# A change to a kernel

A Trainium2 kernel in Tile. Each change is traced through the code before it is run; then its result is given, and at the end why.

## The inputs

From the reference program:

~~~python
kernel_name = 'mk_gps_d1_gnn_r8_0d03de'
~~~

The reference program's inputs, by name, type and shape:

~~~text
x: float32 [6250, 256]
src: int32 [100000]
dst: int32 [100000]
L0_gnn_W1: float32 [256, 256]
L0_gnn_b1: float32 [256]
L0_gnn_W2: float32 [256, 256]
L0_gnn_b2: float32 [256]
L0_mix_kln_weight: float32 [8, 1, 32]
L0_mix_kln_bias: float32 [8, 1, 32]
L0_mix_vln_weight: float32 [8, 1, 32]
L0_mix_vln_bias: float32 [8, 1, 32]
L0_ffn_gate_w: float32 [256, 8]
L0_ffn_gate_b: float32 [8]
L0_ffn_w1: float32 [8, 256, 1024]
L0_ffn_b1: float32 [8, 1024]
L0_ffn_w2: float32 [8, 1024, 256]
L0_ffn_b2: float32 [8, 256]
~~~

## The kernel

This version passes the check below. Parts that the changes do not touch are left out, as marked.

~~~python
from contextlib import ExitStack
import concourse.bass as bass
import concourse.tile as tile
from concourse import mybir
from concourse._compat import with_exitstack
F32 = mybir.dt.float32
BF16 = mybir.dt.bfloat16
F32R = mybir.dt.float32r
I32 = mybir.dt.int32
AF = mybir.ActivationFunctionType
OP = mybir.AluOpType
AX = mybir.AxisListType
ET = mybir.EngineType
P = 128
N = 6250
D = 256
NT = 49
LAST = N - (NT - 1) * P
G = 7
NG = NT // G
DZ = 2 * D
DW = DZ + 2
E_N = 100000
KTOP = 1 << 30
SR, SG = 98, 8
SW = SG * P
REM = E_N - (SR - 1) * SW
PSRC = 54 * P
PAD = 224.0
NB = NT
J0 = 24
JP = J0 // 2
NC = JP + 1
GT = 9
GE = GT * P
NW = NB * NC
BW = 256
NK = (NW + P) // P
NKB = -(-NK * P // NC)
SRT = (SR + 2) * SW
NSC = (E_N + P - 1) // P
AW = D + 2
RW = 2 * D + 2
NOV = (NT + 1) * P
H, HC = 8, 32
NE, F = 8, 1024
FC = F // P
CAP = 977
SLOTS = NE * CAP
CT = (CAP + P - 1) // P
CLAST = CAP - (CT - 1) * P
EPS = 1e-5
NZ = 16
MIX = 0.6
NR = 3
FMAX = 3.4028234663852886e38
def rows(t):
    return P if t < NT - 1 else LAST
@with_exitstack
def gnn_mix_moe_kernel(ctx: ExitStack, tc: tile.TileContext, x, src, dst, w1t, b1g, w2t, b2g,
                       kw, kb, vw, vb, gate_w, gate_b, fw1, fb1, fw2, fb2, out):
    nc = tc.nc
    dram = ctx.enter_context(tc.tile_pool(name="dram", bufs=1, space=bass.MemoryType.DRAM))
    z_d = dram.tile([NT * P, DZ], F32, name="z_d")
    srt_d = dram.tile([SRT], I32, name="srt_d")
    half_d = dram.tile([SR * SW // BW, BW], F32, name="half_d")
    low_d = dram.tile([NKB * NC], I32, name="low_d")
    st_d = dram.tile([64 * NC, 1], I32, name="st_d")
    ovf_d = dram.tile([NOV, AW], F32, name="ovf_d")
    buf_d = dram.tile([SLOTS + NT * P, RW], F32, name="buf_d")
    const = ctx.enter_context(tc.tile_pool(name="const", bufs=1))
    jp = const.tile([P, P], I32, name="jp")
    nc.gpsimd.iota(jp, pattern=[[1, P]], base=0, channel_multiplier=-1)
    ident = const.tile([P, P], F32, name="ident")
    nc.vector.tensor_scalar(ident, jp, 0.0, None, op0=OP.is_equal)
    before = const.tile([P, P], BF16, name="before")
    nc.vector.tensor_scalar(before, jp, 0.0, None, op0=OP.is_gt)
    minus = const.tile([P, P], F32R, name="minus")
    nc.vector.tensor_scalar(minus, ident, -1.0, None, op0=OP.mult)
    ones_b = const.tile([P, P], BF16, name="ones_b")
    nc.vector.memset(ones_b, 1.0)
    ones_f = const.tile([P, P], F32, name="ones_f")
    nc.vector.memset(ones_f, 1.0)
    iot = const.tile([P, 2 * P], I32, name="iot")
    nc.gpsimd.iota(iot, pattern=[[1, 2 * P]], base=0, channel_multiplier=0)
    lane = const.tile([P, P], F32, name="lane")
    nc.vector.tensor_copy(lane, iot[:, :P])
    rev = const.tile([P, NE], F32, name="rev")
    nc.vector.tensor_scalar(rev, iot[:, :NE], -1.0, float(NE), op0=OP.mult, op1=OP.add)
    tok_i = const.tile([P, NT], I32, name="tok_i")
    nc.gpsimd.iota(tok_i, pattern=[[P, NT]], base=SLOTS, channel_multiplier=1)
    tok = const.tile([P, NT], F32, name="tok")
    nc.vector.tensor_copy(tok, tok_i)
    num = const.tile([P, NT], F32, name="num")
    nc.vector.tensor_scalar(num, tok, -float(SLOTS), None, op0=OP.add)
    eps = const.tile([P, 1], F32, name="eps")
    nc.vector.memset(eps, EPS)
    mv1 = const.tile([P, NT, 2], F32, name="mv1")
    rs1 = const.tile([P, NT], F32, name="rs1")
    nm1 = const.tile([P, NT], F32, name="nm1")
    st_r = const.tile([1, NW + 1], I32, name="st_r")
    nscan = const.tile([1, 1], I32, name="nscan")
    gw = const.tile([P, 2, NE], F32, name="gw")
    gb = const.tile([P, NE], F32, name="gb")
    fb1_s = const.tile([P, NE * FC], F32, name="fb1_s")
    wc = const.tile([P, 2, D], F32, name="wc")
    bias = const.tile([P, D], F32, name="bias")
    kwc = const.tile([P, 2], F32, name="kwc")
    kbc = const.tile([P, 2], F32, name="kbc")
    vwr = const.tile([P, D], F32, name="vwr")
    vbr = const.tile([P, D], F32, name="vbr")
    zs_ = ExitStack()
    z_p = zs_.enter_context(tc.tile_pool(name="z", bufs=1))
    z_s = z_p.tile([P, J0, DW], F32R, name="z_s")
    def load_x(t, t0, n):
        full = n if t0 + n < NT else n - 1
        if full < n:
            nc.vector.memset(t[:, n - 1, :], 0.0)
        if full:
            nc.sync.dma_start(t[:, :full, :],
                              x[t0 * P:(t0 + full) * P, :].rearrange("(t p) d -> p t d", p=P))
        if full < n:
            nc.sync.dma_start(t[:LAST, n - 1, :], x[(NT - 1) * P:, :])
    with tc.tile_pool(name="early", bufs=1) as ep, tc.tile_pool(name="work", bufs=2) as wp, \
            tc.tile_pool(name="eps", bufs=1, space=bass.MemoryType.PSUM) as pp:
        s_i = ep.tile([SR, SW], I32, name="s_i")
        d_i = ep.tile([SR, SW], I32, name="d_i")
# ... lines 128 to 132 left out
        w2s = ep.tile([P, 2, D], F32, name="w2s")
# ... lines 134 to 136 left out
        bias2 = ep.tile([P, D], F32, name="bias2")
# ... lines 138 to 145 left out
        nc.scalar.dma_start(fb1_s, fb1)
        zero = ep.tile([P, RW], F32, name="zero")
        nc.gpsimd.memset(zero, 0.0)
        nc.gpsimd.memset(zero[:, RW - 1:], float(NT * P))
        nz = SLOTS // P
        nc.scalar.dma_start(buf_d[:nz * P, :].rearrange("(t p) d -> p t d", p=P),
                            zero[:, None, :].to_broadcast([P, nz, RW]))
        nc.scalar.dma_start(buf_d[nz * P:SLOTS, :], zero[:SLOTS - nz * P, :])
        nc.scalar.dma_start(ovf_d.rearrange("(t p) d -> p t d", p=P),
                            zero[:, None, :AW].to_broadcast([P, NT + 1, AW]))
        padk = ep.tile([2, SW], F32, name="padk")
# ... lines 157 to 159 left out
        kx = ep.tile([SR, SW], F32, name="kx")
        ky = ep.tile([SR, SW], F32, name="ky")
# ... lines 162 to 167 left out
        less_mean = ep.tile([P, P], F32, name="less_mean")
# ... lines 169 to 172 left out
        vu = ep.tile([P, G * 2, P + 1], F32, name="vu")
        nc.gpsimd.memset(vu[:, :, P:], 1.0)
        vh = vu[:, :, :P].rearrange("p k (h e) -> p k h e", e=HC)
        pS = pp.tile([P, 2, P + 2], F32, name="pS")
        xs, us = [], []
        def finish(g, u):
            nc.scalar.activation(vu[:, :, :P], u, AF.Square)
            hs = [P, G * 2, P // HC]
            sd = wp.tile(hs, F32, name="sd")
# ... lines 182 to 190 left out
        def mixer():
            for g in range(NG):
                gs = slice(g * G, (g + 1) * G)
                for n in range(len(xs), min(g + 3, NG)):
                    xs.append(wp.tile([P, G, D], F32, name="xg", bufs=3))
                    load_x(xs[n], n * G, G)
                xg = xs[g]
                st6 = wp.tile([P, G, 6], F32, name="st6")
# ... lines 199 to 206 left out
                u = ep.tile([P, G * 2, P], F32, name="u", bufs=2)
                for t in range(G):
# ... lines 209 to 212 left out
                    zr = z_s[:, tt, :] if tt < J0 else wp.tile([P, DW], F32R, name="zr", bufs=3)
                    xn = wp.tile([P, D], F32, name="xn")
                    nc.scalar.activation(xn, xg[:, t, :], AF.Identity, scale=rs1[:, tt:tt + 1],
                                         bias=nm1[:, tt:tt + 1])
                    pT = pp.tile([P, 2, P], F32, name="pT")
                    for c in range(2):
                        nc.tensor.transpose(pT[:, c, :], xn[:, c * P:(c + 1) * P], ident)
                    xT = wp.tile([P, 2, P], F32, name="xT")
                    nc.scalar.copy(xT, pT)
                    pz = pp.tile([P, D], F32, name="pz", bufs=2)
# ... lines 223 to 228 left out
                    pu = pp.tile([P, 2, P], F32, name="pz", bufs=2)
# ... lines 230 to 238 left out
        def tick():
            nonlocal due
            due += MIX
            while due >= 1:
                due -= 1
                next(pieces, None)
        cur, oth = kx, ky
        HS = SW // 2
        halves = (slice(0, HS), slice(HS, SW))
        def pairs(a, b, j, mirror=False):
            a = a.rearrange("r (m q) -> r m q", q=2 * j)
            b = b.rearrange("r (m q) -> r m q", q=2 * j)
            lo, hi = a[:, :, :j], a[:, :, j:]
            if mirror:
                hi = hi[:, :, ::-1]
            nc.vector.tensor_tensor(b[:, :, :j], lo, hi, op=OP.min)
            nc.vector.tensor_tensor(b[:, :, j:], lo, hi, op=OP.max)
        def step(j, mirror=False):
            nonlocal cur, oth
            pairs(cur, oth, j, mirror)
            cur, oth = oth, cur
            tick()
        def last_steps():
            nonlocal cur, oth
            for hf in halves:
                a, b = cur, oth
                for j in (4, 2, 1):
                    pairs(a[:, hf], b[:, hf], j)
                    a, b = b, a
                tick()
            cur, oth = oth, cur
# ... lines 270 to 274 left out
        def class_starts():
# ... lines 276 to 279 left out
            heads = wp.tile([SR, SR, SW // BW], F32, name="heads", bufs=1)
# ... lines 281 to 283 left out
            pf = pp.tile([P, SG, P], F32, name="pn")
            pf = pf.rearrange("p g r -> p (g r)")[:, :nq]
            nc.tensor.matmul(pf, ones_f[:SR, :], heads.rearrange("r a g -> r (a g)"), start=True, stop=True)
            below = wp.tile([P, NK, nq], BF16, name="below", bufs=1)
            nc.vector.tensor_tensor(below, pf[:, None, :].to_broadcast([P, NK, nq]),
                                    lowk[:, :, None].to_broadcast([P, NK, nq]), op=OP.is_lt)
            blk = wp.tile([P, 2, NK], F32, name="blk", bufs=1)
# ... lines 291 to 293 left out
            bi = wp.tile([P, 2, NK], I32, name="bi", bufs=1)
            nc.vector.tensor_copy(bi[:, 0, :], blk[:, 0, :])
            nc.vector.tensor_scalar(bi[:, 1, :], blk[:, 1, :], float(na), None, op0=OP.add)
            at = wp.tile([P, 2, NK], F32, name="at", bufs=1)
            for h in range(2):
                kb = wp.tile([P, NK, BW], F32, name="kb", bufs=1)
# ... lines 300 to 306 left out
            st_i = wp.tile([P, NK], I32, name="st_i", bufs=1)
# ... lines 308 to 311 left out
            size = wp.tile([1, NB, NC], F32, name="size", bufs=1)
            nc.vector.tensor_tensor(size.rearrange("o b c -> o (b c)"), st_r[:, 1:], st_r[:, :NW], op=OP.subtract)
            nc.vector.tensor_scalar(size[:, :, NC - 1:], size[:, :, NC - 1:], float(P - GE), None, op0=OP.add)
            most = wp.tile([1, 1], F32, name="most", bufs=1)
            nc.vector.tensor_reduce(most, size.rearrange("o b c -> o (b c)"), AX.X, OP.max)
            nc.vector.tensor_scalar(nscan, most, float(P), float(NSC), op0=OP.is_gt, op1=OP.mult)
        low_i = ep.tile([NKB, NC], I32, name="low_i")
        nc.gpsimd.iota(low_i, pattern=[[1, NC]], base=0, channel_multiplier=32)
        nc.vector.tensor_scalar(low_i, low_i, 15, KTOP, op0=OP.logical_shift_left, op1=OP.bitwise_or)
        nc.sync.dma_start(low_d.rearrange("(b c) -> b c", c=NC), low_i)
        lowk = ep.tile([P, NK], F32, name="lowk")
        nc.sync.dma_start(lowk.bitcast(I32), low_d[:NK * P].rearrange("(p k) -> p k", k=NK))
        for q in range(1, 8):
            B = 1 << q
            h = B // 2
            pn = pp.tile([P, SG, P], F32, name="pn")
            pr = pp.tile([P, SG, P], F32, name="pr")
# ... lines 329 to 334 left out
            c, o = (ep.tile([P, SG, SR], F32, name=f"c{i}") for i in range(2))
            low = wp.tile([P, SG, 64], F32, name="low", bufs=1)
# ... lines 337 to 379 left out
            pt = pp.tile([P, SG, P], F32, name="pn")
            lo = wp.tile([SR, SG, P // 2], F32, name="lo", bufs=1)
# ... lines 382 to 400 left out
        for _ in pieces:
            pass
        nc.vector.tensor_add(bias, bias, bias2)
        for c in range(2):
            cs = slice(c * P, (c + 1) * P)
            kwc1, kbc1 = kwc[:, c:c + 1], kbc[:, c:c + 1]
            su = ep.tile([P, P], F32, name="su")
            nc.vector.tensor_scalar(su, ones_f, pS[:, c, P:P + 1], None, op0=OP.mult)
            psr = pp.tile([P, P], F32, name="pz", bufs=2)
            nc.tensor.matmul(psr, su, ident, start=True, stop=True)
            a = ep.tile([P, P], F32, name=f"a{c}")
# ... lines 412 to 414 left out
            k1 = ep.tile([P, 2], F32, name=f"k1{c}")
# ... lines 416 to 424 left out
        for r0, r1 in ((0, 96), (96, SR)):
            nc.sync.dma_start(srt_d[r0 * SW:r1 * SW].rearrange("(r w) -> r w", w=SW), cur.bitcast(I32)[r0:r1])
    def add_rows(ps, lhsT, z, first, last):
        nc.tensor.matmul(ps[:, :AW], lhsT, z[:, D:], start=first, stop=False, skip_group_check=True)
        nc.tensor.matmul(ps[:, :D], lhsT, z[:, :D], start=False, stop=last, skip_group_check=True)
    nit = nc.values_load(nscan[0:1, 0:1], min_val=0, max_val=NSC,
                         skip_runtime_bounds_check_because="zero or NSC by its arithmetic")
    with tc.tile_pool(name="over", bufs=1) as op, \
            tc.tile_pool(name="ops", bufs=1, space=bass.MemoryType.PSUM) as pp:
        own = op.tile([P, 1], I32, name="own")
        nc.gpsimd.iota(own, pattern=[[0, 1]], base=NT * P, channel_multiplier=1)
        ownf = op.tile([P, 1], F32, name="ownf")
        nc.vector.tensor_copy(ownf, own)
        rank = op.tile([P, 1], F32, name="rank")
        nc.vector.tensor_scalar(rank, ownf, -float(NT * P), None, op0=OP.add)
        with tc.For_i(0, nit) as i:
            key = op.tile([P, 1], I32, name="key")
            nc.sync.dma_start(key, srt_d[bass.ds(i * P, P)].rearrange("(p o) -> p o", o=1))
            ngb = op.tile([P, 1], I32, name="ngb")
            nc.vector.tensor_scalar(ngb, key, 7, (1 << 13) - 1, op0=OP.logical_shift_right, op1=OP.bitwise_and)
            bk = op.tile([P, 1], I32, name="bk")
            nc.vector.tensor_scalar(bk, key, 20, 63, op0=OP.logical_shift_right, op1=OP.bitwise_and)
            sr = op.tile([P, 1], I32, name="sr")
            nc.vector.tensor_scalar(sr, key, P - 1, None, op0=OP.bitwise_and)
            nc.vector.scalar_tensor_tensor(sr, bk, float(P), sr, op0=OP.mult, op1=OP.add)
            cl = op.tile([P, 1], I32, name="cl")
            nc.vector.tensor_scalar(cl, ngb, 8, None, op0=OP.logical_shift_right)
            cf = op.tile([P, 1], F32, name="cf")
            nc.vector.tensor_scalar(cf, cl, float(NC - 1), None, op0=OP.min)
            room = op.tile([P, 1], F32, name="room")
# ... lines 455 to 457 left out
            first = op.tile([P, 1], I32, name="first")
# ... lines 459 to 461 left out
            on = op.tile([P, 1], F32, name="on")
            nc.vector.tensor_tensor(on, room, rank, op=OP.is_le)
            real = op.tile([P, 1], F32, name="real")
            nc.vector.tensor_scalar(real, sr, float(NT * P), None, op0=OP.is_lt)
            nc.vector.tensor_mul(on, on, real)
            tf = op.tile([P, 1], F32, name="tf")
# ... lines 468 to 470 left out
            ti = op.tile([P, 1], I32, name="ti")
            nc.vector.tensor_copy(ti, tf)
            wide = op.tile([P, P], F32, name="wide")
            nc.vector.tensor_scalar(wide, ones_f, tf, None, op0=OP.mult)
            pw = pp.tile([P, P], F32, name="pw")
            nc.tensor.transpose(pw, wide, ident)
            eqo = op.tile([P, P], F32R, name="eqo")
            nc.vector.tensor_scalar(eqo, pw, tf, None, op0=OP.is_equal)
            zo = op.tile([P, DW], F32R, name="zo")
# ... lines 480 to 482 left out
            po = pp.tile([P, AW], F32, name="po")
            add_rows(po, eqo, zo, True, True)
            so = op.tile([P, AW], F32, name="so")
# ... lines 486 to 491 left out
    def expert_weights(e):
        wp = wgt[e % 2]
        w1e = wp.tile([P, 2, F], F32, name="w1e")
        nc.scalar.dma_start(w1e, fw1[e].rearrange("(c p) f -> p c f", p=P))
        w2e = wp.tile([P, FC, D], F32, name="w2e")
        nc.scalar.dma_start(w2e, fw2[e].rearrange("(c p) d -> p c d", p=P))
        b2e = wp.tile([P, D], F32, name="b2e")
        nc.scalar.dma_start(b2e, fb2[e:e + 1, :].to_broadcast([P, D]))
        return w1e, w2e, b2e
    with tc.tile_pool(name="gather", bufs=1) as ap_, tc.tile_pool(name="gwork", bufs=2) as wp, \
            tc.tile_pool(name="gps", bufs=1, space=bass.MemoryType.PSUM) as pp:
        tl_ = ExitStack()
        lane_p = pp.tile([P, 2 * P], F32, name="lane_p")
        nc.vector.tensor_copy(lane_p, iot)
        base = ap_.tile([P, NW], I32, name="base")
        nc.gpsimd.iota(base, pattern=[[32, NB], [1, NC]], base=0, channel_multiplier=0)
        nc.vector.tensor_scalar(base, base, 15, KTOP, op0=OP.logical_shift_left, op1=OP.bitwise_or)
# ... lines 509 to 511 left out
        def windows(b):
            n = batch_of[b]
            i = b - batches[n][0]
            if not i:
                keys[n] = (ap_.tile([P, G, GT], I32, name="kg", bufs=2),
                           ap_.tile([G * NC, P], I32, name="kc", bufs=2))
# ... lines 518 to 524 left out
        def decode(n_):
            b0, nb = batches[n_]
            kg, kc = keys.pop(n_)
            idx = ap_.tile([P, G, GT], I32, name="idx", bufs=2)
            nc.vector.tensor_scalar(idx[:, :nb], kg[:, :nb], 7, (1 << 13) - 1, op0=OP.logical_shift_right,
                                    op1=OP.bitwise_and)
            pk = pp.tile([P, G * NC], F32, name="pc", bufs=2)
            n = nb * NC
            nc.tensor.transpose(pk[:, :n], kc.bitcast(F32)[:n], ident[:n, :n])
            ci = ap_.tile([P, G * NC], I32, name="ci", bufs=2)
            nvl = ap_.tile([P, G * NC], F32, name="nvl", bufs=2)
            sll = ap_.tile([P, G * NC], F32, name="sll", bufs=2)
# ... lines 537 to 542 left out
            sn = ap_.tile([P, G, GT], I32, name="sn", bufs=2)
# ... lines 544 to 547 left out
            lf = ap_.tile([P, G, GT], F32, name="lf", bufs=2)
# ... lines 549 to 555 left out
        for i in range(NZ):
            zt = ap_.tile([P, DW], F32R, name=f"zb{i}")
            nc.gpsimd.memset(zt.bitcast(F32)[:, DZ:], 1.0)
            zb.append(zt)
        def one_hots(b):
            idx, lf, nvl, sll = dec.pop(b)
            on = wp.tile([P, JP, 2 * P], BF16, name="on")
            nc.vector.tensor_tensor(on, lane_p[:, None, :].to_broadcast([P, JP, 2 * P]),
                                    nvl.to_broadcast([P, JP, 2 * P]), op=OP.is_equal)
            od = wp.tile([P, JP, P], BF16, name="od")
            nc.vector.tensor_tensor(od, lane_p[:, None, :P].to_broadcast([P, JP, P]),
                                    sll.to_broadcast([P, JP, P]), op=OP.is_equal)
            og = wp.tile([P, GT, P], F32R, name="og")
            nc.vector.tensor_tensor(og, lane_p[:, None, :P].to_broadcast([P, GT, P]),
                                    lf.to_broadcast([P, GT, P]), op=OP.is_equal)
            return idx, on, od, og
        listed, used = [], [0]
        def gathers():
            while listed and listed[0][0] < used[0] + NZ:
                n, i = listed.pop(0)
                nc.gpsimd.indirect_dma_start(
                    out=zb[n % NZ].bitcast(F32)[:, :DZ], out_offset=None, in_=z_d,
                    in_offset=bass.IndirectOffsetOnAxis(ap=i, axis=0))
        def counts(on, od, j0):
            n = min(4, J0 - j0)
            pc = pp.tile([P, 4, P], F32, name="pc", bufs=2)
            for j in range(j0, j0 + n):
                nc.tensor.matmul(pc[:, j - j0, :], on[:, j // 2, (j % 2) * P:(j % 2 + 1) * P],
                                 od[:, j // 2, :], start=True, stop=True, skip_group_check=True)
            cn = wp.tile([P, 4, P], F32R, name="cn", bufs=3)
            nc.scalar.copy(cn[:, :n, :], pc[:, :n, :])
            return cn
        def transposed(x_, name):
            pT = lp.tile([P, 2, P], F32, name="pT")
            for c in range(2):
                nc.tensor.transpose(pT[:, c, :], x_[:, c * P:(c + 1) * P], ident)
            xT = wp.tile([P, 2, P], F32, name=name)
            nc.scalar.copy(xT, pT)
            return xT
        wgt = [ctx.enter_context(tc.tile_pool(name="wgt0", bufs=1, side="right"))]
        ahead = [expert_weights(0)]
        ebase = ap_.tile([P, NT + 1, NE], F32, name="ebase")
        nc.vector.memset(ebase[:, 0, :], 0.0)
        lp = tl_.enter_context(tc.tile_pool(name="lps", bufs=1, space=bass.MemoryType.PSUM))
# ... lines 600 to 602 left out
        def inputs(b):
            k = group_of[b]
            if b == groups[k][0]:
                tokens[k] = (wp.tile([P, G, RW], F32, name="row", bufs=NR),
                             wp.tile([P, G, 6], F32, name="st6"), wp.tile([P, G, 2], F32, name="mv"))
            t = b - groups[k][0]
            load_x(tokens[k][0][:, t:t + 1, D:2 * D], b, 1)
            ovs[b] = wp.tile([P, AW], F32, name="ov", bufs=3)
            nc.sync.dma_start(ovs[b], ovf_d[b * P:(b + 1) * P, :])
        def place(b):
            k = group_of[b]
            return tokens[k], b - groups[k][0]
        def normed(b):
            (row, _, _), t = place(b)
            xn = wp.tile([P, D], F32, name="xn")
            nc.scalar.activation(xn, row[:, t, D:2 * D], AF.Identity, scale=rs1[:, b:b + 1],
                                 bias=nm1[:, b:b + 1])
            xTs[b] = transposed(xn, "xT")
        def projected(b):
            (row, _, _), t = place(b)
            xt = row[:, t, D:2 * D]
            py = lp.tile([P, D], F32, name="py")
            xT = xTs.pop(b)
            for c in range(2):
                nc.tensor.matmul(py, xT[:, c, :], wc[:, c, :], start=(c == 0), stop=(c == 1))
            nc.vector.tensor_add(xt, xt, bias)
            nc.vector.tensor_add(xt, xt, py)
        def meaned(b, pa):
            (row, st6, mv), t = place(b)
            xt = row[:, t, D:2 * D]
            ov = ovs.pop(b)
            nc.vector.tensor_add(ov, ov, pa)
            rc = wp.tile([P, 1], F32, name="rc", bufs=4)
            nc.vector.tensor_scalar(rc, ov[:, D:D + 1], 1.0, None, op0=OP.max)
            nc.vector.reciprocal(rc, rc)
            nc.vector.scalar_tensor_tensor(xt, ov[:, :D], rc, xt, op0=OP.mult, op1=OP.add)
            nc.vector.bn_stats(st6[:, t, :], xt)
            nc.vector.bn_aggr(mv[:, t, :], st6[:, t, :])
        def gate_pieces(k):
# ... lines 642 to 645 left out
            rs = wp.tile([P, G], F32, name="rs")
            nc.scalar.activation(rs[:, :n], mv[:, :n, 1], AF.Sqrt, bias=eps)
            nc.vector.reciprocal(rs[:, :n], rs[:, :n])
            lgr = lp.tile([P, 3, G * NE], F32, name="lgr")
            lgp = lgr[:, 0, :].rearrange("p (t e) -> p t e", e=NE)
            rkp = lgr[:, 1:, :]
# ... lines 652 to 660 left out
            def work(name, dt=F32):
                return wp.tile([P, G, NE], dt, name=name)[:, :n]
            def small(name, dt=F32):
                return wp.tile([P, G], dt, name=name)[:, :n]
# ... lines 665 to 677 left out
            nc.vector.tensor_tensor(lg, lg, mxb, op=OP.subtract)
# ... lines 679 to 694 left out
            nc.vector.tensor_mul(row[:, :n, RW - 2], prb, kept)
            nc.vector.tensor_copy(row[:, :n, RW - 1], num[:, gs])
            first = small("first")
            nc.vector.tensor_scalar(first, sel, -float(CAP), float(NE * CAP), op0=OP.mult, op1=OP.add)
            sl = small("sl")
            nc.vector.scalar_tensor_tensor(sl, pos, float(CAP - 1), first, op0=OP.min, op1=OP.add)
            nc.vector.tensor_sub(sl, sl, tok[:, gs])
            nc.vector.tensor_mul(sl, sl, kept)
            slot_s = small("slot_s", I32)
            nc.vector.tensor_add(slot_s, sl, tok[:, gs])
            yield
            for t in range(n):
                r = rows(g0 + t)
                st = nc.gpsimd.indirect_dma_start(
                    out=buf_d, out_offset=bass.IndirectOffsetOnAxis(ap=slot_s[:r, t:t + 1], axis=0),
                    in_=row[:r, t, :], in_offset=None)
                tc.declare_no_dep(st.ins, group="dispatch", reason="each token has a row of its own")
                tc.add_to_no_dep_group("dispatch", st.ins)
                yield
            full = n if g0 + n < NT else n - 1
# ... lines 715 to 721 left out
        for b in range(-1, NB):
# ... lines 723 to 742 left out
            pa = pp.tile([P, AW], F32, name="pa", bufs=2)
# ... lines 744 to 775 left out
    with tc.tile_pool(name="wgt1", bufs=1) as w1_, tc.tile_pool(name="ffn", bufs=2) as wp, \
            tc.tile_pool(name="fps", bufs=1, space=bass.MemoryType.PSUM) as pp:
        wgt.append(w1_)
        ahead.append(expert_weights(1))
        for e in range(NE):
            w1e, w2e, b2e = ahead.pop(0)
            bt = wp.tile([P, CT, RW], F32, name="bt")
            r0 = e * CAP
            rl = r0 + (CT - 1) * P
            nc.sync.dma_start(bt[:, :CT - 1, :], buf_d[r0:rl, :].rearrange("(t p) d -> p t d", p=P))
            nc.sync.dma_start(bt[:CLAST, CT - 1, :], buf_d[rl:r0 + CAP, :])
            bT = wp.tile([P, 2, CAP], F32, name="bT")
            for t in range(CT):
                n = P if t < CT - 1 else CLAST
                pT = pp.tile([P, 2, P], F32, name="pT", bufs=2)
                for c in range(2):
                    nc.tensor.transpose(pT[:, c, :n], bt[:n, t, c * P:(c + 1) * P], ident[:n, :n])
                nc.vector.tensor_copy(bT[:, :, t * P:t * P + n], pT[:, :, :n])
            hm = wp.tile([P, FC, CAP], F32, name="hm")
            half = (CAP + 1) // 2
            for f in range(FC):
                for c0, c1 in ((0, half), (half, CAP)):
                    pu = pp.tile([P, half], F32, name="pu", bufs=3)
                    for c in range(2):
                        nc.tensor.matmul(pu[:, :c1 - c0], w1e[:, c, f * P:(f + 1) * P], bT[:, c, c0:c1],
                                         start=(c == 0), stop=(c == 1))
                    nc.scalar.activation(hm[:, f, c0:c1], pu[:, :c1 - c0], AF.Relu,
                                         bias=fb1_s[:, e * FC + f:e * FC + f + 1])
            tki = wp.tile([P, CT], I32, name="tki")
            nc.vector.tensor_copy(tki[:, :CT - 1], bt[:, :CT - 1, RW - 1])
            nc.vector.tensor_copy(tki[:CLAST, CT - 1:], bt[:CLAST, CT - 1:, RW - 1])
            for t in range(CT):
                n = P if t < CT - 1 else CLAST
                pd = pp.tile([P, D], F32, name="pd", bufs=2)
                for f in range(FC):
                    nc.tensor.matmul(pd[:n], hm[:, f, t * P:t * P + n], w2e[:, f, :], start=(f == 0),
                                     stop=(f == FC - 1))
                yt = wp.tile([P, D], F32, name="yt", bufs=3)
                nc.vector.tensor_add(yt[:n], pd[:n], b2e[:n])
                nc.vector.tensor_scalar(yt[:n], yt[:n], bt[:n, t, RW - 2:RW - 1], None, op0=OP.mult)
                lim = wp.tile([P, D], F32, name="lim", bufs=3)
                low = wp.tile([P, D], F32, name="low")
                ok = wp.tile([P, D], I32, name="ok")
                nc.vector.tensor_scalar(lim[:n], yt[:n], FMAX, 1e4, op0=OP.is_gt, op1=OP.mult)
                nc.vector.tensor_scalar(low[:n], yt[:n], -FMAX, 1e4, op0=OP.is_lt, op1=OP.mult)
                nc.vector.tensor_sub(lim[:n], lim[:n], low[:n])
                nc.vector.tensor_scalar(ok[:n], yt[:n], 0.0, 0.0, op0=OP.mult, op1=OP.is_equal)
                nc.vector.copy_predicated(lim[:n], ok[:n], yt[:n])
                nc.vector.tensor_add(lim[:n], lim[:n], bt[:n, t, D:2 * D])
                st = nc.gpsimd.indirect_dma_start(
                    out=out, out_offset=bass.IndirectOffsetOnAxis(ap=tki[:n, t:t + 1], axis=0),
                    in_=lim[:n], in_offset=None, bounds_check=N - 1, oob_is_err=False)
                tc.declare_no_dep(st.ins, group="result", reason="each token has one slot")
                tc.add_to_no_dep_group("result", st.ins)
            if e + 2 < NE:
                ahead.append(expert_weights(e + 2))
_IN = [
# ... lines 833 to 841 left out
_LAY = {
# ... lines 843 to 847 left out
def kernel(**inputs):
# ... lines 849 to 853 left out
    for name, given, lay in _IN:
        a = _np.ascontiguousarray(_LAY[lay](_np.asarray(inputs[given])))
        arrays[f"in_{name}_dram"] = a
        args[name] = nc.dram_tensor(f"in_{name}_dram", a.shape, mybir.dt.from_np(a.dtype),
                                    kind="ExternalInput").ap()
    out = nc.dram_tensor("out_dram", (N, D), F32, kind="ExternalOutput").ap()
# ... lines 860 to 864 left out
~~~

## The check

Each version is built for the chip and then run in the instruction-level simulator with its race detector on. The run must end, and the outputs must be finite and agree with the reference within bounds. A version can fail by a data race, a semaphore race, a deadlock, NaN or inf, wrong values, a read of memory that it has not written, or a refusal by the build. The simulator fills memory that was never written with NaN and refuses most reads of bytes that still belong to an earlier tile. Tile gives a tile its slot at its first write; tiles of one tag take their slots in the order in which the code first writes them, while other ready work may be reordered; a deadlock over slots is found when the kernel is built.

## Change 1, to the kernel above

~~~diff
--- before.py
+++ after.py
@@ -40,17 +40,18 @@
 SRT = (SR + 2) * SW
 NSC = (E_N + P - 1) // P
 AW = D + 2
-RW = 2 * D + 2
+RW = 2 * D + 1
 NOV = (NT + 1) * P
 H, HC = 8, 32
 NE, F = 8, 1024
 FC = F // P
 CAP = 977
-SLOTS = NE * CAP
-CT = (CAP + P - 1) // P
-CLAST = CAP - (CT - 1) * P
+ET_ = -(-CAP // P)
+SP_ = ET_ // 2
+NS = 32
+S0 = 24
 EPS = 1e-5
-NZ = 16
+NZ = 13
 MIX = 0.6
 NR = 3
 FMAX = 3.4028234663852886e38
@@ -67,7 +68,7 @@
     low_d = dram.tile([NKB * NC], I32, name="low_d")
     st_d = dram.tile([64 * NC, 1], I32, name="st_d")
     ovf_d = dram.tile([NOV, AW], F32, name="ovf_d")
-    buf_d = dram.tile([SLOTS + NT * P, RW], F32, name="buf_d")
+    buf_d = dram.tile([(NT + 1) * P, RW], F32, name="buf_d")
     const = ctx.enter_context(tc.tile_pool(name="const", bufs=1))
     jp = const.tile([P, P], I32, name="jp")
     nc.gpsimd.iota(jp, pattern=[[1, P]], base=0, channel_multiplier=-1)
@@ -88,11 +89,21 @@
     rev = const.tile([P, NE], F32, name="rev")
     nc.vector.tensor_scalar(rev, iot[:, :NE], -1.0, float(NE), op0=OP.mult, op1=OP.add)
     tok_i = const.tile([P, NT], I32, name="tok_i")
-    nc.gpsimd.iota(tok_i, pattern=[[P, NT]], base=SLOTS, channel_multiplier=1)
-    tok = const.tile([P, NT], F32, name="tok")
-    nc.vector.tensor_copy(tok, tok_i)
-    num = const.tile([P, NT], F32, name="num")
-    nc.vector.tensor_scalar(num, tok, -float(SLOTS), None, op0=OP.add)
+    nc.gpsimd.iota(tok_i, pattern=[[P, NT]], base=0, channel_multiplier=1)
+    none = const.tile([P, NT], F32, name="none")
+    nc.vector.tensor_scalar(none, tok_i, float(N), 1000.0, op0=OP.is_ge, op1=OP.mult)
+    is_tok = const.tile([P, 1], F32, name="is_tok")
+    nc.vector.tensor_scalar(is_tok, none[:, NT - 1:], 0.0, None, op0=OP.is_equal)
+    prow = const.tile([P, 1], F32, name="prow")
+    nc.vector.tensor_copy(prow, tok_i[:, :1])
+    tnum = const.tile([P, NT], F32, name="tnum")
+    nc.vector.tensor_scalar(tnum, iot[:, :NT], 1.0, None, op0=OP.add)
+    cj = const.tile([P, 2], F32, name="cj")
+    for j in range(2):
+        nc.vector.tensor_scalar(cj[:, j:j + 1], prow, -float(j), None, op0=OP.add)
+    idx_s = const.tile([P, 2 * NS], I32, name="idx_s")
+    tki_s = const.tile([P, 2 * NS], I32, name="tki_s")
+    exp_s = const.tile([1, NS + 1], I32, name="exp_s")
     eps = const.tile([P, 1], F32, name="eps")
     nc.vector.memset(eps, EPS)
     mv1 = const.tile([P, NT, 2], F32, name="mv1")
@@ -102,7 +113,6 @@
     nscan = const.tile([1, 1], I32, name="nscan")
     gw = const.tile([P, 2, NE], F32, name="gw")
     gb = const.tile([P, NE], F32, name="gb")
-    fb1_s = const.tile([P, NE * FC], F32, name="fb1_s")
     wc = const.tile([P, 2, D], F32, name="wc")
     bias = const.tile([P, D], F32, name="bias")
     kwc = const.tile([P, 2], F32, name="kwc")
@@ -143,14 +153,9 @@
         nc.scalar.dma_start(vbr, vb[None, :].to_broadcast([P, D]))
         nc.scalar.dma_start(gw, gate_w.rearrange("(c p) e -> p c e", p=P))
         nc.scalar.dma_start(gb, gate_b[None, :].to_broadcast([P, NE]))
-        nc.scalar.dma_start(fb1_s, fb1)
         zero = ep.tile([P, RW], F32, name="zero")
         nc.gpsimd.memset(zero, 0.0)
-        nc.gpsimd.memset(zero[:, RW - 1:], float(NT * P))
-        nz = SLOTS // P
-        nc.scalar.dma_start(buf_d[:nz * P, :].rearrange("(t p) d -> p t d", p=P),
-                            zero[:, None, :].to_broadcast([P, nz, RW]))
-        nc.scalar.dma_start(buf_d[nz * P:SLOTS, :], zero[:SLOTS - nz * P, :])
+        nc.scalar.dma_start(buf_d[:1, :], zero[:1, :])
         nc.scalar.dma_start(ovf_d.rearrange("(t p) d -> p t d", p=P),
                             zero[:, None, :AW].to_broadcast([P, NT + 1, AW]))
         padk = ep.tile([2, SW], F32, name="padk")
@@ -489,15 +494,16 @@
             nc.gpsimd.indirect_dma_start(out=ovf_d, out_offset=bass.IndirectOffsetOnAxis(ap=ti, axis=0),
                                          in_=so, in_offset=None)
             nc.vector.tensor_scalar(rank, rank, float(P), None, op0=OP.add)
-    def expert_weights(e):
-        wp = wgt[e % 2]
+    def expert_weights(wp, e):
         w1e = wp.tile([P, 2, F], F32, name="w1e")
-        nc.scalar.dma_start(w1e, fw1[e].rearrange("(c p) f -> p c f", p=P))
+        nc.sync.dma_start(w1e, fw1[bass.ds(e, 1)].rearrange("e (c p) f -> p (e c) f", p=P))
         w2e = wp.tile([P, FC, D], F32, name="w2e")
-        nc.scalar.dma_start(w2e, fw2[e].rearrange("(c p) d -> p c d", p=P))
+        nc.sync.dma_start(w2e, fw2[bass.ds(e, 1)].rearrange("e (c p) d -> p (e c) d", p=P))
+        b1e = wp.tile([P, FC], F32, name="b1e")
+        nc.sync.dma_start(b1e, fb1[:, bass.ds(e * FC, FC)])
         b2e = wp.tile([P, D], F32, name="b2e")
-        nc.scalar.dma_start(b2e, fb2[e:e + 1, :].to_broadcast([P, D]))
-        return w1e, w2e, b2e
+        nc.sync.dma_start(b2e, fb2[bass.ds(e, 1), :].to_broadcast([P, D]))
+        return w1e, w2e, b1e, b2e
     with tc.tile_pool(name="gather", bufs=1) as ap_, tc.tile_pool(name="gwork", bufs=2) as wp, \
             tc.tile_pool(name="gps", bufs=1, space=bass.MemoryType.PSUM) as pp:
         tl_ = ExitStack()
@@ -592,14 +598,16 @@
             xT = wp.tile([P, 2, P], F32, name=name)
             nc.scalar.copy(xT, pT)
             return xT
-        wgt = [ctx.enter_context(tc.tile_pool(name="wgt0", bufs=1, side="right"))]
-        ahead = [expert_weights(0)]
-        ebase = ap_.tile([P, NT + 1, NE], F32, name="ebase")
+        weights = {0: expert_weights(ctx.enter_context(tc.tile_pool(name="wgt0", bufs=1, side="right")), 0)}
+        ebase = const.tile([P, NT + 1, NE], F32, name="ebase")
         nc.vector.memset(ebase[:, 0, :], 0.0)
         lp = tl_.enter_context(tc.tile_pool(name="lps", bufs=1, space=bass.MemoryType.PSUM))
         groups = [(g * G, G) for g in range(NG - 1)] + [(NT - 7, 4), (NT - 3, 3)]
         group_of = [k for k, (_, n) in enumerate(groups) for _ in range(n)]
         tokens, ovs, xTs, gate = {}, {}, {}, {}
+        LG = 3 * G * NE
+        places = const.tile([P, 2 * NE * ET_], F32, name="places")
+        nc.vector.memset(places, 0.0)
         def inputs(b):
             k = group_of[b]
             if b == groups[k][0]:
@@ -646,9 +654,9 @@
             rs = wp.tile([P, G], F32, name="rs")
             nc.scalar.activation(rs[:, :n], mv[:, :n, 1], AF.Sqrt, bias=eps)
             nc.vector.reciprocal(rs[:, :n], rs[:, :n])
-            lgr = lp.tile([P, 3, G * NE], F32, name="lgr")
-            lgp = lgr[:, 0, :].rearrange("p (t e) -> p t e", e=NE)
-            rkp = lgr[:, 1:, :]
+            lgr = lp.tile([P, LG + 2 * NE * ET_], F32, name="lgr")
+            lgp = lgr[:, :G * NE].rearrange("p (t e) -> p t e", e=NE)
+            rkp = lgr[:, G * NE:LG].rearrange("p (i c) -> p i c", i=2)
             for t in range(n):
                 nc.vector.tensor_scalar(hn[:, t, :], row[:, t, D:2 * D], mv[:, t, 0:1], rs[:, t:t + 1],
                                         op0=OP.subtract, op1=OP.mult)
@@ -675,6 +683,8 @@
             oh = work("ohe", BF16)
             nc.vector.tensor_tensor(oh, rev[:, None, :].to_broadcast(shape),
                                     sel[:, :, None].to_broadcast(shape), op=OP.is_equal)
+            if g0 + n == NT:
+                nc.vector.tensor_scalar(oh[:, n - 1, :], oh[:, n - 1, :], is_tok, None, op0=OP.mult)
             nc.vector.tensor_tensor(lg, lg, mxb, op=OP.subtract)
             nc.scalar.activation(lg, lg, AF.Exp)
             prb = small("prb")
@@ -692,26 +702,42 @@
             nc.vector.tensor_reduce(pos, pv, AX.X, OP.add)
             kept = small("kept")
             nc.vector.tensor_scalar(kept, pos, float(CAP), None, op0=OP.is_lt)
-            nc.vector.tensor_mul(row[:, :n, RW - 2], prb, kept)
-            nc.vector.tensor_copy(row[:, :n, RW - 1], num[:, gs])
-            first = small("first")
-            nc.vector.tensor_scalar(first, sel, -float(CAP), float(NE * CAP), op0=OP.mult, op1=OP.add)
-            sl = small("sl")
-            nc.vector.scalar_tensor_tensor(sl, pos, float(CAP - 1), first, op0=OP.min, op1=OP.add)
-            nc.vector.tensor_sub(sl, sl, tok[:, gs])
-            nc.vector.tensor_mul(sl, sl, kept)
-            slot_s = small("slot_s", I32)
-            nc.vector.tensor_add(slot_s, sl, tok[:, gs])
+            nc.vector.tensor_mul(row[:, :n, RW - 1], prb, kept)
+            hi = small("hi")
+            nc.vector.tensor_scalar(hi, pos, float(CAP), 1000.0, op0=OP.is_ge, op1=OP.mult)
+            nc.vector.tensor_add(hi, hi, none[:, gs])
+            nc.vector.scalar_tensor_tensor(hi, sel, -float(ET_), hi, op0=OP.mult, op1=OP.add)
+            pi = small("pi", I32)
+            nc.vector.tensor_copy(pi, pos)
+            qi = small("qi", I32)
+            nc.vector.tensor_scalar(qi, pi, 7, None, op0=OP.logical_shift_right)
+            qf = small("qf")
+            nc.vector.tensor_copy(qf, qi)
+            nc.vector.scalar_tensor_tensor(hi, qf, float(NE * ET_), hi, op0=OP.add, op1=OP.add)
+            nc.vector.tensor_scalar(pi, pi, P - 1, None, op0=OP.bitwise_and)
+            lo = small("lo")
+            nc.vector.tensor_copy(lo, pi)
+            full = n if g0 + n < NT else n - 1
+            r0 = (g0 + 1) * P
+            nc.sync.dma_start(buf_d[r0:r0 + full * P, :].rearrange("(t p) d -> p t d", p=P), row[:, :full, :])
+            if full < n:
+                nc.sync.dma_start(buf_d[NT * P:NT * P + LAST, :], row[:LAST, n - 1, :])
             yield
+            pa_ = wp.tile([P, G, P], BF16, name="pa_", bufs=1)[:, :n]
+            nc.vector.tensor_tensor(pa_, lane_p[:, None, :P].to_broadcast([P, n, P]),
+                                    lo[:, :, None].to_broadcast([P, n, P]), op=OP.is_equal)
+            nt = NE * ET_
+            pe_ = wp.tile([P, G, nt], BF16, name="pe_", bufs=1)[:, :n]
+            nc.vector.tensor_tensor(pe_, lane_p[:, None, :nt].to_broadcast([P, n, nt]),
+                                    hi[:, :, None].to_broadcast([P, n, nt]), op=OP.is_equal)
+            pb_ = wp.tile([P, G, 2, nt], BF16, name="pb_", bufs=1)[:, :n]
+            nc.vector.tensor_scalar(pb_[:, :, 0, :], pe_, prow, None, op0=OP.mult)
+            nc.vector.tensor_tensor(pb_[:, :, 1, :], pe_, tnum[:, gs, None].to_broadcast([P, n, nt]), op=OP.mult)
             for t in range(n):
-                r = rows(g0 + t)
-                st = nc.gpsimd.indirect_dma_start(
-                    out=buf_d, out_offset=bass.IndirectOffsetOnAxis(ap=slot_s[:r, t:t + 1], axis=0),
-                    in_=row[:r, t, :], in_offset=None)
-                tc.declare_no_dep(st.ins, group="dispatch", reason="each token has a row of its own")
-                tc.add_to_no_dep_group("dispatch", st.ins)
-                yield
-            full = n if g0 + n < NT else n - 1
+                nc.tensor.matmul(lgr[:, LG:], pa_[:, t, :], pb_[:, t].rearrange("p a c -> p (a c)"), start=(t == 0),
+                                 stop=(t == n - 1), skip_group_check=True)
+            nc.vector.tensor_add(places, places, lgr[:, LG:])
+            yield
             nc.sync.dma_start(out[g0 * P:(g0 + full) * P, :].rearrange("(t p) d -> p t d", p=P),
                               row[:, :full, D:2 * D])
             if full < n:
@@ -773,62 +799,125 @@
                 pass
         tl_.close()
     zs_.close()
-    with tc.tile_pool(name="wgt1", bufs=1) as w1_, tc.tile_pool(name="ffn", bufs=2) as wp, \
-            tc.tile_pool(name="fps", bufs=1, space=bass.MemoryType.PSUM) as pp:
-        wgt.append(w1_)
-        ahead.append(expert_weights(1))
-        for e in range(NE):
-            w1e, w2e, b2e = ahead.pop(0)
-            bt = wp.tile([P, CT, RW], F32, name="bt")
-            r0 = e * CAP
-            rl = r0 + (CT - 1) * P
-            nc.sync.dma_start(bt[:, :CT - 1, :], buf_d[r0:rl, :].rearrange("(t p) d -> p t d", p=P))
-            nc.sync.dma_start(bt[:CLAST, CT - 1, :], buf_d[rl:r0 + CAP, :])
-            bT = wp.tile([P, 2, CAP], F32, name="bT")
-            for t in range(CT):
-                n = P if t < CT - 1 else CLAST
-                pT = pp.tile([P, 2, P], F32, name="pT", bufs=2)
+    with tc.tile_pool(name="table", bufs=1) as tp, tc.tile_pool(name="wgt", bufs=3) as wgt, \
+            tc.tile_pool(name="ffn", bufs=2) as wp, tc.tile_pool(name="fps", bufs=1, space=bass.MemoryType.PSUM) as pp:
+        def row_of(name, n=NE):
+            return tp.tile([P, n], F32, name=name)
+        cnt, cum = row_of("cnt"), row_of("cum")
+        nc.vector.tensor_scalar(cnt, ebase[:, NT, :], float(CAP), float(2 * P - 1), op0=OP.min, op1=OP.add)
+        cni = tp.tile([P, NE], I32, name="cni")
+        nc.vector.tensor_copy(cni, cnt)
+        nc.vector.tensor_scalar(cni, cni, 8, None, op0=OP.logical_shift_right)
+        nc.vector.tensor_copy(cum, cni)
+        nc.vector.tensor_scalar(cum[:, :1], cum[:, :1], 1.0, None, op0=OP.max)
+        for e in range(1, NE):
+            nc.vector.tensor_add(cum[:, e:e + 1], cum[:, e:e + 1], cum[:, e - 1:e])
+        gone = tp.tile([P, NS, NE], F32, name="gone")
+        nc.vector.tensor_tensor(gone, cum[:, None, :].to_broadcast([P, NS, NE]),
+                                lane[:, :NS, None].to_broadcast([P, NS, NE]), op=OP.is_le)
+        exp_f, beg, col = row_of("exp_f", NS), row_of("beg", NS), row_of("col", NS)
+        nc.vector.tensor_reduce(exp_f, gone, AX.X, OP.add)
+        nc.vector.tensor_mul(gone, gone, cum[:, None, :].to_broadcast([P, NS, NE]))
+        nc.vector.tensor_reduce(beg, gone, AX.X, OP.max)
+        nc.vector.tensor_sub(beg, lane[:, :NS], beg)
+        nc.vector.scalar_tensor_tensor(col, exp_f, float(SP_), beg, op0=OP.mult, op1=OP.add)
+        nc.vector.tensor_scalar(col, col, 2.0, None, op0=OP.mult)
+        nc.vector.tensor_scalar(exp_s[:, :NS], exp_f[:1, :], float(NE - 1), None, op0=OP.min)
+        nc.vector.tensor_copy(exp_s[:, NS:], cum[:1, NE - 1:])
+        nt = NE * ET_
+        pick = tp.tile([P, NS, 2], F32, name="pick")
+        nc.vector.tensor_tensor(pick[:nt], col[:nt, :, None].to_broadcast([nt, NS, 2]),
+                                cj[:nt, None, :].to_broadcast([nt, NS, 2]), op=OP.is_equal)
+        plc = tp.tile([P, nt], F32, name="plc")
+        nc.vector.scalar_tensor_tensor(plc, places[:, nt:], float(P), places[:, :nt], op0=OP.mult, op1=OP.add)
+        pT = pp.tile([P, 2, P], F32, name="pT")
+        nc.tensor.transpose(pT[:nt, 0, :], plc, ident)
+        plT = tp.tile([P, P], F32, name="plT")
+        nc.vector.tensor_copy(plT[:nt], pT[:nt, 0, :])
+        nc.tensor.matmul(pT[:, 1, :2 * NS], plT[:nt], pick[:nt].rearrange("p s j -> p (s j)"), start=True, stop=True)
+        nc.vector.tensor_copy(idx_s, pT[:, 1, :2 * NS])
+        nc.vector.tensor_scalar(plT[:, :2 * NS], pT[:, 1, :2 * NS], float(P), float(NT * P), op0=OP.is_lt,
+                                op1=OP.mult)
+        nc.vector.scalar_tensor_tensor(plT[:, :2 * NS], pT[:, 1, :2 * NS], -float(P), plT[:, :2 * NS], op0=OP.add,
+                                       op1=OP.add)
+        nc.vector.tensor_copy(tki_s, plT[:, :2 * NS])
+        bts, bTs, hms, experts = {}, {}, {}, {}
+        def fetch(s, n=4):
+            if s not in experts:
+                _, es = nc.values_load_multi_w_load_instructions(
+                    exp_s[0:1, s:s + n], engines=[ET.SP], min_val=0, max_val=NE - 1,
+                    skip_runtime_bounds_check_because="the number of an expert")
+                experts.update({s + i: e for i, e in enumerate(es)})
+            if s:
+                weights[s] = expert_weights(wgt, experts[s])
+            bts[s] = wp.tile([P, 2, RW], F32, name="bt", bufs=4)
+            for j in range(2):
+                nc.gpsimd.indirect_dma_start(
+                    out=bts[s][:, j, :], out_offset=None, in_=buf_d,
+                    in_offset=bass.IndirectOffsetOnAxis(ap=idx_s[:, 2 * s + j:2 * s + j + 1], axis=0))
+        def turned(s):
+            pT = pp.tile([P, 2, 2, P], F32, name="pB", bufs=2)
+            for j in range(2):
                 for c in range(2):
-                    nc.tensor.transpose(pT[:, c, :n], bt[:n, t, c * P:(c + 1) * P], ident[:n, :n])
-                nc.vector.tensor_copy(bT[:, :, t * P:t * P + n], pT[:, :, :n])
-            hm = wp.tile([P, FC, CAP], F32, name="hm")
-            half = (CAP + 1) // 2
+                    nc.tensor.transpose(pT[:, c, j, :], bts[s][:, j, c * P:(c + 1) * P], ident)
+            bTs[s] = wp.tile([P, 2, 2 * P], F32, name="bT")
+            nc.vector.tensor_copy(bTs[s], pT.rearrange("p c j q -> p c (j q)"))
+        def up(s):
+            w1e, _, b1e, _ = weights[s]
+            hms[s] = wp.tile([P, FC, 2 * P], F32, name="hm")
+            bT = bTs.pop(s)
             for f in range(FC):
-                for c0, c1 in ((0, half), (half, CAP)):
-                    pu = pp.tile([P, half], F32, name="pu", bufs=3)
-                    for c in range(2):
-                        nc.tensor.matmul(pu[:, :c1 - c0], w1e[:, c, f * P:(f + 1) * P], bT[:, c, c0:c1],
-                                         start=(c == 0), stop=(c == 1))
-                    nc.scalar.activation(hm[:, f, c0:c1], pu[:, :c1 - c0], AF.Relu,
-                                         bias=fb1_s[:, e * FC + f:e * FC + f + 1])
-            tki = wp.tile([P, CT], I32, name="tki")
-            nc.vector.tensor_copy(tki[:, :CT - 1], bt[:, :CT - 1, RW - 1])
-            nc.vector.tensor_copy(tki[:CLAST, CT - 1:], bt[:CLAST, CT - 1:, RW - 1])
-            for t in range(CT):
-                n = P if t < CT - 1 else CLAST
+                pu = pp.tile([P, 2 * P], F32, name="pu", bufs=3)
+                for c in range(2):
+                    nc.tensor.matmul(pu, w1e[:, c, f * P:(f + 1) * P], bT[:, c, :], start=(c == 0), stop=(c == 1))
+                nc.scalar.activation(hms[s][:, f, :], pu, AF.Relu, bias=b1e[:, f:f + 1])
+        def down(s):
+            _, w2e, _, b2e = weights.pop(s)
+            hm, bt = hms.pop(s), bts.pop(s)
+            for j in range(2):
                 pd = pp.tile([P, D], F32, name="pd", bufs=2)
                 for f in range(FC):
-                    nc.tensor.matmul(pd[:n], hm[:, f, t * P:t * P + n], w2e[:, f, :], start=(f == 0),
-                                     stop=(f == FC - 1))
+                    nc.tensor.matmul(pd, hm[:, f, j * P:(j + 1) * P], w2e[:, f, :], start=(f == 0), stop=(f == FC - 1))
                 yt = wp.tile([P, D], F32, name="yt", bufs=3)
-                nc.vector.tensor_add(yt[:n], pd[:n], b2e[:n])
-                nc.vector.tensor_scalar(yt[:n], yt[:n], bt[:n, t, RW - 2:RW - 1], None, op0=OP.mult)
+                nc.vector.tensor_add(yt, pd, b2e)
+                nc.vector.tensor_scalar(yt, yt, bt[:, j, RW - 1:RW], None, op0=OP.mult)
                 lim = wp.tile([P, D], F32, name="lim", bufs=3)
                 low = wp.tile([P, D], F32, name="low")
                 ok = wp.tile([P, D], I32, name="ok")
-                nc.vector.tensor_scalar(lim[:n], yt[:n], FMAX, 1e4, op0=OP.is_gt, op1=OP.mult)
-                nc.vector.tensor_scalar(low[:n], yt[:n], -FMAX, 1e4, op0=OP.is_lt, op1=OP.mult)
-                nc.vector.tensor_sub(lim[:n], lim[:n], low[:n])
-                nc.vector.tensor_scalar(ok[:n], yt[:n], 0.0, 0.0, op0=OP.mult, op1=OP.is_equal)
-                nc.vector.copy_predicated(lim[:n], ok[:n], yt[:n])
-                nc.vector.tensor_add(lim[:n], lim[:n], bt[:n, t, D:2 * D])
+                nc.vector.tensor_scalar(lim, yt, FMAX, 1e4, op0=OP.is_gt, op1=OP.mult)
+                nc.vector.tensor_scalar(low, yt, -FMAX, 1e4, op0=OP.is_lt, op1=OP.mult)
+                nc.vector.tensor_sub(lim, lim, low)
+                nc.vector.tensor_scalar(ok, yt, 0.0, 0.0, op0=OP.mult, op1=OP.is_equal)
+                nc.vector.copy_predicated(lim, ok, yt)
+                nc.vector.tensor_add(lim, lim, bt[:, j, D:2 * D])
                 st = nc.gpsimd.indirect_dma_start(
-                    out=out, out_offset=bass.IndirectOffsetOnAxis(ap=tki[:n, t:t + 1], axis=0),
-                    in_=lim[:n], in_offset=None, bounds_check=N - 1, oob_is_err=False)
-                tc.declare_no_dep(st.ins, group="result", reason="each token has one slot")
+                    out=out, out_offset=bass.IndirectOffsetOnAxis(ap=tki_s[:, 2 * s + j:2 * s + j + 1], axis=0),
+                    in_=lim, in_offset=None, bounds_check=N - 1, oob_is_err=False)
+                tc.declare_no_dep(st.ins, group="result", reason="each token has one place")
                 tc.add_to_no_dep_group("result", st.ins)
-            if e + 2 < NE:
-                ahead.append(expert_weights(e + 2))
+        for s in range(3):
+            fetch(s)
+        turned(0)
+        up(0)
+        for s in range(S0):
+            if s + 3 < S0:
+                fetch(s + 3)
+            if s + 1 < S0:
+                turned(s + 1)
+                up(s + 1)
+            down(s)
+        used_s = nc.values_load(exp_s[0:1, NS:], min_val=1, max_val=NS,
+                                skip_runtime_bounds_check_because="the number of pairs")
+        def rest(s, n):
+            with tc.If(used_s > s):
+                for i in range(s, s + n):
+                    fetch(i, n)
+                    turned(i)
+                    up(i)
+                    down(i)
+                if s + n < NS:
+                    rest(s + n, 2 if n < 4 and s + n + 2 < NS - 2 else NS - s - n)
+        rest(S0, 2)
 _IN = [
     ("x", "x", None), ("src", "src", None), ("dst", "dst", None),
     ("w1t", "L0_gnn_W1", "T"), ("b1g", "L0_gnn_b1", None),
~~~

### Trace

1. The hunks, in order.
   - Constants: `RW` goes 514 → 513, `ET_=8`, `SP_=4`, `NS=32`, `S0=24`, `NZ=13`. `buf_d` becomes `[6400, 513]`, indexed by token.
   - `const` gains `none`, `is_tok`, `prow`, `tnum`, `cj`, `idx_s`, `tki_s`, `exp_s`, and later `ebase` and `places`. `fb1_s`, `tok` and `num` go.
   - The zero fill of `buf_d` shrinks to row 0.
   - `expert_weights(wp, e)` moves to the SP queue with a runtime expert, and adds `b1e`.
   - `lgr` becomes one row of 168+128 fp32.
   - `gate_pieces` masks padded tokens, stores rows straight to `buf_d`, and accumulates a place table by matmul.
   - The FFN becomes 24 unconditional pairs plus nested `tc.If` blocks, with gathers by `idx_s` and scatters by `tki_s`.

2. Place encoding. `sel` comes from `rev`, so for expert e it is 8-e. `hi` is -8(8-e) + q + 64 = 8e+q, with q = pos>>7. The last kept position, 976, gives q=7. A dropped or padded token gets +1000 and matches none of the 64 lanes. `lo` is pos&127. So `pa_` by `pb_` puts p and t+1 at (lo, 8e+q). The values 127 and 49 are exact in bf16, and each place receives at most one token. This encoding is right.

3. PSUM of `lgr`. 296 fp32 is 1184 bytes, one bank as before. Does `start=(t == 0)` damage the logits or ranks there? By the Trainium skill's page on PSUM, `first_mm` clears written-bits over the bank, not data. The printed table chain then accumulates its own 128 columns. `lgr` is now also used after one more `yield`. The loop that advances the generators is left out, so whether two groups overlap there is not judged.

4. PSUM of the FFN: `pT` 1, `pB` 2 (each 2·2·128·4 = 2048 bytes), `pu` 3, `pd` 2. That is 8 of 8 banks, and the gather pools are closed by then. It fits.

5. SBUF. The FFN holds 3·17440 bytes of weights, 4·4104 of `bt`, 16384 of `hm` and 4096 of `bT`, with about 10 KiB of work tiles, far below 208 KiB. In the gather phase the three dropped `zb` tiles free 6168 bytes against 4480 for `pa_`, `pe_`, `pb_`. The `const` growth is about 2.6 KiB, of which 1600 bytes is `ebase` moved from `ap_`. Late allocation in an outer pool already occurs: `base` is an `ap_` tile made after `gwork` opens.

6. Pair table. `cnt` = min(count, 977)+255, shifted by 8, gives ceil(count/256), at most 4, so at most 32 pairs. `cum[0]` is at least 1, so pair 0 is always expert 0, matching the preloaded `weights[0]`. For pair s, `exp_f` counts the experts finished, and `col` = 2(4e + offset). `pick` selects partitions col and col+1 of the 64. For an unused s, `exp_f` = 8, `col` ≥ 64, nothing is picked and the value is 0. `ebase[:, NT, :]` is filled in left-out lines; the `is_tok` mask keeps padding out of it.

7. Slot deadlock over `wgt`? Weights 1, 2, 3 fill the three slots. At s=1, `fetch(4)` needs the slot of weights 1, whose last reader is `down(1)`, later in the code. That reader runs on TensorE and VectorE, and `up(2)` needs weights 2, already issued. Nothing `down(1)` needs lies behind the waiting SP transfer. `bt` 4 needs `bt` 0, already finished by `down(0)`. At s=20, `fetch(23)` is last. No cycle appears.

8. The conditional tail: `rest(24,2)`, then `rest(26,2)`, since 28<30; then 28+2<30 is false, giving `rest(28,4)`, ending at 32. The `exp_s` slices 24:26, 26:28 and 28:32 are all written (33 columns).

9. Gather index. A real token has plc = (t+1)·128+p, and its row was stored from `r0 = (g0 + 1) * P`. An empty place gives 0, and row 0 is zeroed. The unwritten rows 1..127 and 6378..6399 are never named. Tile orders the stores before the gathers, since both name `buf_d`. Unwritten reads are excluded.

10. Scatter index. The first line makes `(v < 128) * float(NT * P)`, and the second makes `v + -128 + that`. For a real token, v=(t+1)·128+p gives t·128+p, the token itself. For an empty place, v=0 gives 0 - 128 + 6272 = 6144. Does the bound drop it? `bounds_check=N - 1` is 6249, and 6144 ≤ 6249, so the write is made. Row 6144 is tile 48, partition 0, a genuine token. The removed code used 6272 for empties, above the bound; the subtraction of 128 now pulls the marker back into range.

11. What lands there. The gathered row 0 is all zero, so `yt` is multiplied by gate 0 and the added `bt[:, j, D:2 * D]` is 0; `lim` is 0. Every empty place thus writes a zero row over `out[6144]`. How many empties are there? 32 experts-by-pairs places hold at most 6250 tokens; pairs are rounded up per expert and the first 24 always run. With about 781 tokens per expert, each last pair has around 240 empties. Expert 7's last pair comes after all others, so zeros are written late, even within one scatter alongside real rows.

12. Can row 6144 survive? Only if its own scatter landed after all zero writes. The scatters share the no-dependency group "result", and the skill's DMA page says that repeated destinations in one transfer keep just one writer, with no order between transfers. Expert 7's last pair, whose second half is mostly or wholly empty, comes at the end, so survival is unlikely. A dropped token 6144 would lose its residual too.

13. Weighing. The certain fault is the marker 6144 inside the bound, which leaves a finite zero row in place of a token's 256 outputs. The marker also makes the declared group's "each token has one place" false, so overlapping scatter writes could be reported as a race if actual addresses are compared; the passing scatters hit distinct rows, so the printed code does not settle that. Slots, banks and table arithmetic close. The forecast is wrong values, a race second, with a small chance that one bad row of 6250 falls within the bounds.

Verdict before the run: it gives wrong values (chance of passing: 17 in 100).

### Result

The version failed with a data race.

~~~text
RaceCondition: Single-core race (core 0)
WRITE(out_dram) without proper synchronization with prior op WRITE(out_dram) that updates DMASW7_49 to 944, but this WRITE only waited on DMASW7_49 >= 928. Both are SDMA packets (numbered per (queue, engine) ring, over the whole run, in the order their producers registered them): prior is packets on SWDGE queue 0 (qPoolDynamic) engines 6,7,8,9,10,11,12,13,14,15 (#467 on engine 0); current is packets on SWDGE queue 0 (qPoolDynamic) engines 0,1,2,3,4,5,6,7,8,9,10,11,12,13,14,15 (#468 on engine 0): the two DMAs spray these bytes over their engines differently (or the simulator does not know which [cut]
Prior Instruction I-13998 :  PL DMACopy wait:S[DVE_49]>=1732 out=[dt.float32@out_dram_set:[[256, 6250], [1, 256]]] in=[dt.float32@lim_13987_set:[[256, 128], [1, 256]], dt.int32@tki_s_99_set+4:[[64, 128], [1, 1]], R[Pool_val_6249_13996]] queue=qPoolDynamic mode=Copy oob_is_err=False cce_op=AluOpType.bypass single_packet=False ant_dge_precooked=False  update:S[DMASW7_49]+=16
Current Instruction I-14022 :  PL DMACopy wait:S[DVE_49]>=1741 out=[dt.float32@out_dram_set:[[256, 6250], [1, 256]]] in=[dt.float32@lim_14011_set:[[256, 128], [1, 256]], dt.int32@tki_s_99_set+5:[[64, 128], [1, 1]], R[Pool_val_6249_14020]] queue=qPoolDynamic mode=Copy oob_is_err=False cce_op=AluOpType.bypass single_packet=False ant_dge_precooked=False  update:S[DMASW0_49]+=16
~~~

## Trying a fix

Step 10 found this fault, and step 13 allowed for a race. The two unordered scatters in the message, `tki_s` +4 and +5 (`s` = 2, `j` = 0 and 1), both write `out` and both repeat the empty-place marker 6144, which passes the limit 6249. Empty places need a marker above it.

~~~diff
--- before.py
+++ after.py
@@ -837,5 +837,5 @@
         nc.tensor.matmul(pT[:, 1, :2 * NS], plT[:nt], pick[:nt].rearrange("p s j -> p (s j)"), start=True, stop=True)
         nc.vector.tensor_copy(idx_s, pT[:, 1, :2 * NS])
-        nc.vector.tensor_scalar(plT[:, :2 * NS], pT[:, 1, :2 * NS], float(P), float(NT * P), op0=OP.is_lt,
+        nc.vector.tensor_scalar(plT[:, :2 * NS], pT[:, 1, :2 * NS], float(P), float((NT + 1) * P), op0=OP.is_lt,
                                 op1=OP.mult)
         nc.vector.scalar_tensor_tensor(plT[:, :2 * NS], pT[:, 1, :2 * NS], -float(P), plT[:, :2 * NS], op0=OP.add,
~~~

An empty place now gives 0 - 128 + 6400 = 6272, above 6249, so its write is dropped. A real token has v of at least 128, adds nothing and keeps its own row, so the scatters become disjoint. Shapes, slots and banks stay as they were, and the build got through. What remains open is a fault hidden behind the early stop, in the later pairs, the `tc.If` tail or the values. A pass is more likely than not. Chance of passing: 80 in 100.

The patched version passed the check.

The run confirms that the build, the race detector and the bounds all accept the patched version, which was not run on a chip. The patch cures the fault and adds no order: pairs, table and the "result" group stay, and nothing is given up. "Both repeat the empty-place marker" is inferred, since the message prints no indices; one side could be the real token 6144. No printed line repeats the slip.

## Why change 1 failed

The group "result" removes the order between scatters, so its claim "each token has one place" must hold for every row that passes `bounds_check`. With the marker in range it does not: two places can then share row 6144, as two empties or as an empty and the real token. Before the change, empties carried `float(NT * P)`, 6272, with nothing subtracted, and the bound dropped them.

A chip would be harmed. The Trainium skill's page on DMA orders nothing between such DMAs and says that one duplicate within a DMA lands. Even in order, a zero row from a later pair would most likely follow the real one.

The trace in hindsight. Steps 10 to 12 found the marker, the shared row and the missing order. Step 13 weighed them wrongly: "could be reported as a race if actual addresses are compared; ... the printed code does not settle that". It ranked wrong values first. The check runs with the race detector on, and a race ends the run before outputs are compared. The printed `declare_no_dep` drops the order between scatters, and pair after pair can write one row.

Step 11 is also loose: "Expert 7's last pair comes after all others" overlooks pairs beyond the used ones that still run, among the first 24 or in a block of the conditional tail, and that write zeros as well; step 12 repeats this when it puts that pair "at the end". Step 11 counts empties by an assumed 781 tokens per expert, although the conflict arose in the early pair `s=2`.

The patched version does not have the step 10 fault, and its pass bears out the table, slot and bank arithmetic only as far as this check reaches.

To carry over. When a change moves an out-of-range marker through an offset, compute its final value against `bounds_check`. If it lands in range under a no-dependency group, the colliding writes of two unordered scatters are a race first and wrong values second.
